# A change to a kernel

A Trainium2 kernel in raw Bass. Each change is traced through the code before it is run; then its result is given, and at the end why.

## The inputs

The reference program's inputs, by name, type and shape:

~~~text
x: float32 [4, 256, 256]
ctx_512: float32 [4, 256, 64]
L0_attn_q_kernel: float32 [256, 2048]
L0_attn_k_kernel: float32 [256, 512]
L0_attn_v_kernel: float32 [256, 512]
L0_attn_out_kernel: float32 [2048, 256]
L0_xattn_W_k: float32 [64, 64]
L0_xattn_b_k: float32 [64]
L0_xattn_ln_gamma: float32 [256]
L0_xattn_ln_beta: float32 [256]
L0_ffn_gate_w: float32 [256, 64]
L0_ffn_bias: float32 [64]
L0_ffn_w_gate: float32 [64, 256, 96]
L0_ffn_w_up: float32 [64, 256, 96]
L0_ffn_w_down: float32 [64, 96, 256]
L0_ffn_ws_gate: float32 [256, 96]
L0_ffn_ws_up: float32 [256, 96]
L0_ffn_ws_down: float32 [96, 256]
L1_attn_Wq: float32 [256, 1536]
L1_attn_Wk: float32 [256, 1536]
L1_attn_Wv: float32 [256, 384]
L1_attn_Wb: float32 [256, 12]
L1_attn_Wa: float32 [256, 12]
L1_attn_Wg: float32 [256, 384]
L1_attn_Wo: float32 [384, 256]
L1_attn_conv_wq: float32 [1536, 4]
L1_attn_conv_wk: float32 [1536, 4]
L1_attn_conv_wv: float32 [384, 4]
L1_attn_A_log: float32 [12]
L1_attn_dt_bias: float32 [12]
L1_attn_norm_w: float32 [32]
L1_xattn_Wq: float32 [2048, 256]
L1_xattn_w_kc_q: float32 [16, 128, 192]
L1_xattn_w_kc_kv: float32 [16, 128, 64]
L1_xattn_W_qr: float32 [16, 192, 64]
L1_xattn_W_kr: float32 [16, 64, 64]
L1_xattn_Wo: float32 [256, 2048]
L1_ffn_sim_matrix: float32 [256, 16]
L1_ffn_gates: float32 [16]
L1_ffn_q_proj: float32 [16, 256, 128]
L1_ffn_k_proj: float32 [16, 256, 128]
L1_ffn_v_proj: float32 [16, 256, 128]
L1_ffn_o_proj: float32 [16, 128, 256]
~~~

## The kernel

This version passes the check below. Parts that the changes do not touch are left out, as marked.

~~~python
from contextlib import ExitStack
import numpy as np
import concourse.bass as bass
from concourse import mybir
F32 = mybir.dt.float32
I32 = mybir.dt.int32
U32 = mybir.dt.uint32
ALU = mybir.AluOpType
ACT = mybir.ActivationFunctionType
AX = mybir.AxisListType.X
ds = bass.ds
P = 128
BATCH, SEQ, DIM, CTX = 4, 256, 256, 64
# ... lines 14 to 19 left out
M_E, M_K, M_F, M_GROUPS, M_KG, M_SCALE = 64, 6, 96, 8, 4, 2.5
M_CAP = 2 * (2 * 128 * M_K // M_E)
D_H, D_K, D_V, D_CONV = 12, 128, 32, 4
# ... lines 23 to 25 left out
def constants():
# ... lines 27 to 56 left out
    small = pair_table(CTX)
# ... lines 58 to 72 left out
    def c(self, name):
        off, n = self.at[name]
        return self.const[:, off:off + n]
# ... lines 76 to 82 left out
def clear_ended(nc):
    sems = [s for own in ENDED for s in own]
# ... lines 85 to 87 left out
def tools(nc, ctx, tag):
    own = []
    ctx.callback(lambda: ENDED.append(own))
    def sb(name, shape, dt=F32):
        return ctx.enter_context(nc.sbuf_tensor(f"{tag}_{name}", shape, dt))
    def ps(name, shape, dt=F32):
        return ctx.enter_context(nc.psum_tensor(f"{tag}_{name}", shape, dt))
    def sem(name):
        own.append(nc.alloc_semaphore(f"{tag}_{name}"))
        return own[-1]
    return sb, ps, sem
def window_attention(nc, env, cross, ew, lf, x_in, const_in, wq, wk, wv, wo):
# ... lines 100 to 105 left out
    TURNS = UN // 2
    START = sum(env.at[n][1] for n in ("ident", "a_cos", "a_sin", "a_mask"))
    with ExitStack() as ctx:
        sb, ps, sem = tools(nc, ctx, "wa")
# ... lines 110 to 132 left out
        with nc.Block() as block:
# ... lines 134 to 148 left out
            def _(pe):
# ... lines 150 to 157 left out
                with pe.Fori(0, A_KV) as g:
# ... lines 159 to 188 left out
                    def turn(j):
# ... lines 190 to 196 left out
                        bank = lg[:, 0, :] if j == TURNS - 1 else po[:, j % 2, :]
# ... lines 198 to 300 left out
            def _(act):
                credit(act, swapped, capped_done, exp_done, enc_copied)
                def swap_halves(g, n):
                    act.wait_ge(projected, done(g, PJ, n + 1))
                    act.wait_ge(sin_done, done(g, QCH, n - 1))
                    act.copy(swap[0:HALF, n % 2, :], q_bank[n % 4][HALF:P, :]).then_inc(swapped, 1)
                    act.copy(swap[HALF:P, n % 2, :], q_bank[n % 4][0:HALF, :]).then_inc(swapped, 1)
# ... lines 308 to 313 left out
                def copy_turned(g, j):
# ... lines 315 to 317 left out
                    bank = lg[:, 0, :] if j == TURNS - 1 else po[:, j % 2, :]
                    act.copy(encT[:, i:i + 2, SEQ * b:SEQ * b + SEQ], bank.rearrange("p (i t) -> p i t", i=2)).then_inc(enc_copied, 1)
                act.dma_start(env.const[:, 0:P], const_in[:, 0:P]).then_inc(ident_loaded, 16)
                act.dma_start(env.const[:, P:START], const_in[:, P:START]).then_inc(tables_loaded, 16)
                for th in range(2):
                    act.wait_ge(x_turned, 2 * th + 2)
                    act.copy(env.xT[:, 1, 512 * th:512 * th + 512], x_tp[th][1]).then_inc(x_high, 1)
# ... lines 325 to 342 left out
        sb, _, sem = tools(nc, ctx, "lf")
# ... lines 344 to 348 left out
        sb, _, sem = tools(nc, ctx, "cw")
# ... lines 350 to 363 left out
def cross_with_norms(nc, env, cross, ew, lf, latent_w, latent):
    SCALE, EPS, H = float(DIM) ** -0.5, 1e-6, TILES // 2
    RING = 4
    with ExitStack() as ctx:
        sb, ps, sem = tools(nc, ctx, "xc")
# ... lines 369 to 389 left out
        tile_ready, turned, o_done, o_copied, sim_done, shift_done = (
            sem(n) for n in ("tile_ready", "turned", "o_done", "o_copied", "sim_done", "shift_done"))
# ... lines 392 to 397 left out
        with nc.Block() as block:
# ... lines 399 to 414 left out
            def _(pe):
# ... lines 416 to 422 left out
                def turn(ready, bank, done_sem, th, kc):
# ... lines 424 to 428 left out
                def attend(c):
# ... lines 430 to 433 left out
                    mm.then_inc(o_done, 1)
# ... lines 435 to 456 left out
                for k in range(KC):
                    bank = kp[:, k, 0:384].rearrange("p (n c) -> p n c", n=3)
# ... lines 459 to 476 left out
            def _(act):
# ... lines 478 to 482 left out
                act.copy(kv[:], kt[:, 0, :].rearrange("p (t d) -> p t d", d=CTX)).then_inc(kv_copied, 1)
                for th in range(2):
                    act.wait_ge(turned, 2 * th + 2)
                    act.copy(env.xT[:, 1, 512 * th:512 * th + 512], tp[:, 2 * th + 1, :]).then_inc(copied[th], 1)
# ... lines 487 to 497 left out
                act.copy(kt2.rearrange("p (t d) -> p t d", d=CTX), kt[:, 1, :].rearrange("p (t d) -> p t d", d=CTX)).then_inc(l_kept, 1)
# ... lines 499 to 509 left out
                act.copy(m3[:, 2, CTX:P], kt[:, 0, 256 + CTX:384]).then_inc(l_copied, 1)
                act.wait_ge(mo_done, 1)
                act.copy(mo, kt[:, 1, 0:DIM]).then_inc(l_copied, 1)
                act.wait_ge(o_done, 2)
                for th in range(2):
                    act.wait_ge(turned2, 2 * th + 2)
                    act.copy(env.xT[:, 1, 512 * th:512 * th + 512], (kp, kt)[th][:, 1, :]).then_inc(copied2, 1)
                view = ew.x_rows.rearrange("(t p) c -> p t c", p=P)
                for n in range(2):
                    act.wait_ge(tile2_ready, H * n + H)
                    act.dma_start(view[:, H * n:H * n + H, :], env.x[:, H * n:H * n + H, :]).then_inc(ew.kept, 16)
            @block.vector
            def _(dve):
# ... lines 523 to 542 left out
                for c in range(2):
                    dve.wait_ge(o_done, c + 1)
# ... lines 545 to 574 left out
                dve.wait_ge(o_done, 2)
# ... lines 576 to 614 left out
class Experts:
    def __init__(self, nc, ctx, a, x_rows, placed):
        sb, _, sem = tools(nc, ctx, "mw")
# ... lines 618 to 623 left out
        self.router_loaded, self.shared_loaded, self.cleared, self.filled, self.kept = (
            sem(n) for n in ("router_loaded", "shared_loaded", "cleared", "filled", "kept"))
# ... lines 626 to 651 left out
def routed_experts(nc, env, ew, first, lf, latent_w, pairs):
    G, GE, NG = M_GROUPS, M_E // M_GROUPS, M_GROUPS4
    A, B = slice(0, M_CAP), slice(M_PAD, M_PAIR)
    with ExitStack() as ctx:
        sb, ps, sem = tools(nc, ctx, "me")
# ... lines 657 to 676 left out
        routed, scored, gate_done, up_done, s_silu, s_copied, s_done = (
            sem(n) for n in ("routed", "scored", "gate_done", "up_done", "s_silu", "s_copied", "s_done"))
# ... lines 679 to 700 left out
        both, rest, merged = sb("both", [M_E, 2 * M_CAP]), sb("rest", [M_E, 2 * M_CAP]), sb("merged", [M_E, M_CAP])
        half_listed, brought = sem("half_listed"), sem("brought")
        clear_ended(nc)
        with nc.Block() as block:
# ... lines 705 to 727 left out
            def _(pe):
# ... lines 729 to 739 left out
                def absorb_w(n):
# ... lines 741 to 748 left out
                    for k in range(KC):
                        bank = tp[:, k, 0:384].rearrange("p (n c) -> p n c", n=3)
# ... lines 751 to 780 left out
                pe.matmul(op[0:M_E, 1, 2 * M_E:2 * M_E + M_CAP], env.c("ident")[M_E:P, M_E:P], lists[M_E:P, :], start=True, stop=True).then_inc(brought, 1)
# ... lines 782 to 785 left out
                pe.transpose(op[:, 1, M_E:2 * M_E], tails[:].rearrange("e j s -> e (j s)"), env.c("ident")[0:M_E, 0:M_E]).then_inc(lists_turned, 1)
# ... lines 787 to 855 left out
                pe.wait_ge(s_done, 2)
# ... lines 857 to 883 left out
            def _(act):
# ... lines 885 to 889 left out
                for c in range(2):
                    act.wait_ge(up_done, c + 1)
                    act.copy(s_u[:, c, :], ht[0:M_F, c, :]).then_inc(s_copied, 1)
                act.wait_ge(pw_cleared, 1)
                for n in range(OTHERS):
# ... lines 895 to 898 left out
                    act.copy(pw[n % 2][:, 0:768].rearrange("p (k n) -> p k n", k=KC), tp[:, :, 0:384]).then_inc(wabs_kept, 1)
# ... lines 900 to 903 left out
                    act.copy(pw[n % 2][:, 1152:1408], ht[:, 1, 0:DIM]).then_inc(pw_kept, 1)
# ... lines 905 to 910 left out
                def keep(g):
                    act.wait_ge(heads_done, g + 1)
                    act.copy(ew.rows[:, 3 * (g // 2) + g % 2, :], op[:, 0, DIM * (g % 2):DIM * (g % 2) + DIM]).then_inc(heads_kept, 1)
                    if g % 2:
                        act.wait_ge(tails_done, g // 2 + 1)
                        act.copy(ew.rows[:, 3 * (g // 2) + 2, :], op[:, 1, 0:DIM]).then_inc(tails_kept, 1)
# ... lines 917 to 929 left out
                for th in range(2):
                    act.wait_ge(turned, 2 * th + 2)
                    act.copy(env.xT[:, 1, 512 * th:512 * th + 512], (hp, op)[th][:, 1, :]).then_inc(copied, 1)
            @block.vector
            def _(dve):
# ... lines 935 to 1004 left out
                for n, j, pick in ((0, 4, "m_head"), (1, 8, "m_tail")):
                    own = env.c(pick).rearrange("p (o j) -> p o j", o=1).to_broadcast([P, M_E // j, j])
# ... lines 1007 to 1018 left out
                for c in range(2):
                    dve.wait_ge(s_silu, c + 1)
                    dve.wait_ge(s_copied, c + 1)
                    dve.tensor_tensor(s_u[:, c, :], s_h[:, c, :], s_u[:, c, :], ALU.mult).then_inc(s_done, 1)
# ... lines 1023 to 1106 left out
            def _(pool):
# ... lines 1108 to 1115 left out
                pool.wait_ge(ew.kept, 32)
# ... lines 1117 to 1152 left out
D_N = D_H * D_V
# ... lines 1154 to 1156 left out
        sb, _, sem = tools(nc, ctx, "df")
# ... lines 1158 to 1171 left out
def delta_attention(nc, env, first, lf, latent, a, blk_a, blk_t, blk_tt):
    wq, wk = a["L1_attn_Wq"], a["L1_attn_Wk"]
    C, N8, H16 = 2, 2 * BATCH, 16
    LAG_LEVELS, LAG_CHAIN, LAG_NORM = 3, 4, 5
    EPS = 1e-6
    RINGS = dict(silu1=6, AT=4, PT=5, k0=5)
    heads = lambda i: i if 0 <= i < D_H else None
    with ExitStack() as ctx:
        sb, ps, sem = tools(nc, ctx, "dh")
# ... lines 1181 to 1185 left out
        silu1 = [sb(f"silu1_{q}", [P, 2, BATCH, P]) for q in range(RINGS["silu1"])]
# ... lines 1187 to 1192 left out
        AT = [sb(f"AT{q}", [P, N8, P]) for q in range(RINGS["AT"])]
        PT = [sb(f"PT{q}", [P, N8, P]) for q in range(RINGS["PT"])]
        k0 = [sb(f"k0_{q}", [P, BATCH, P]) for q in range(RINGS["k0"])]
        Ab, Tm, Tb, tmp = sb("Ab", [P, H16 * H16]), sb("Tm", [P, H16 * H16]), sb("Tb", [P, H16 * H16]), sb("tmp", [P, 64])
        TT = [sb(f"TT{q}", [P, N8, P]) for q in range(2)]
# ... lines 1198 to 1204 stand in the diff
        z, u_, s_, s2, poly, up2, soft = (sb(n, [P, TILES, D_H]) for n in ("z", "u", "s", "s2", "poly", "up2", "soft"))
        stats, mv, var, rstd, half = sb("stats", [P, TILES, 6]), sb("mv", [P, TILES, 2]), sb("var", [P, TILES]), sb("rstd", [P, TILES]), sb("half", [P, TILES])
        early = sb("early", [P, 1])
        vT = [lf.area[:, 512 * q:512 * q + 512].rearrange("p (b t) -> p b t", b=2) for q in range(4)]
        wo_s, wg_s, nw = sb("wo", [P, 3, DIM]), sb("wg", [P, KC, D_N]), sb("nw", [P, 1])
        osq, ms, orstd = sb("osq", [P, TILES, D_V]), sb("ms", [P, D_H, TILES]), sb("orstd", [P, D_H, TILES])
# ... lines 1211 to 1227 left out
        r_done, sol_done, dl0_done, de_done, s_done, o_done, s_copied, ks_done = (
            sem(n) for n in ("r_done", "sol_done", "dl0_done", "de_done", "s_done", "o_done", "s_copied", "ks_done"))
        o0_stored, r_scaled, r1_done, qs_done, ks_flat, ks_kept, dl1_done, or_done, o1_stored = (
            sem(n) for n in ("o0_stored", "r_scaled", "r1_done", "qs_done", "ks_flat", "ks_kept", "dl1_done", "or_done", "o1_stored"))
# ... lines 1232 to 1235 left out
            sem(n) for n in ("v_projected", "v_tapped", "v_conv", "v_silu", "v_turned", "v_copied"))
        o_squared, o_summed, o_small, o_rstd, o_normed = (sem(n) for n in ("o_squared", "o_summed", "o_small", "o_rstd", "o_normed"))
        gated, gate_silu, weighted, og_done, og_turned, og_copied, out_done, added = (
# ... lines 1239 to 1244 stand in the diff
            if value > 0:
                engine.wait_ge(s, value)
        by_cb = lambda h, x: par[:, h, x, :].rearrange("p (b c) -> p c b", c=C)
        spread = lambda x, n: x.rearrange("p (b o) -> p b o", o=1).to_broadcast([P, BATCH, n])
        chunk = lambda i, c: silu0[i % 2] if c == 0 else silu1[i % RINGS["silu1"]]
        LAST, PAIRS = D_H - 1, D_H // 2
        spaces = [(own[:], KS[:]), (decay[:, 0:2048 - 2 * P], decay[:, 2048 - 2 * P:])]
        cut = lambda x, lo, n, shape, **k: spaces[x == LAST][0][:, lo:lo + n].rearrange(shape, **k)
        x4, x5, x6 = (lambda l: cut(l, 0, 128, "p (t c) -> p t c", t=N8)), (lambda l: cut(l, 128, 256, "p (t c) -> p t c", t=N8)), (lambda l: cut(l, 384, 512, "p (t c) -> p t c", t=N8))
# ... lines 1254 to 1259 stand in the diff
        bank = lambda h: lv if h == LAST else bd
        small = lambda h, n, q=0: bank(h)[:, n, P * q:P * q + P].rearrange("p (b d) -> p b d", d=D_V)
        level_heads = lambda i: [i - LAG_LEVELS] if LAG_LEVELS <= i < D_H - 2 + LAG_LEVELS else [LAST - 1, LAST] if i == D_H - 2 + LAG_LEVELS else []
        chain_heads = lambda i: [i - LAG_CHAIN] if LAG_CHAIN <= i < D_H - 2 + LAG_CHAIN else [LAST - 1, LAST] if i == D_H - 2 + LAG_CHAIN else []
# ... lines 1264 to 1268 left out
        spare = [x[:].rearrange("p t (n i) -> p (t n i)", n=1) for x in (PT[3], PT[4], AT[3])]
# ... lines 1270 to 1273 left out
        with nc.Block() as block:
            @block.sync
            def _(sp):
                def weights(a):
                    need(sp, projected, 4 * (a - 1))
                    for m, src in enumerate((wk, wq)):
                        sp.dma_start(w[a % 2][:, m, :, :], src.rearrange("(k p) n -> p k n", p=P)[:, :, D_K * a:D_K * a + D_K]).then_inc(w_loaded[a % 2], 16)
                def blocks_out(i):
                    row = 64 * (i // 2 % 2) + 32 * (i % 2)
                    sp.wait_ge(a_done, 4 * i + 4)
                    for q in range(4):
                        part = slice(32 * q, 32 * q + 32)
                        dst = blk_a[row + 8 * q:row + 8 * q + 8, :].rearrange("t (s i) -> s t i", i=32)
                        sp.dma_start(dst, AT[i % RINGS["AT"]][part, :, part]).then_inc(at_out, 16)
                def solve_io(g):
                    rows = slice(64 * (g % 2), 64 * (g % 2) + 64)
                    sp.wait_ge(at_out, 128 * (g + 1))
                    need(sp, solve_step, STEPS * g)
# ... lines 1292 to 1295 left out
                    for q in range(2):
                        need(sp, u_in[q], 64 * (g - 1))
                        need(sp, tt_in[q], 64 * (g - 1))
# ... lines 1299 to 1310 left out
                def blocks_in(l):
                    row = 64 * (l // 2 % 2) + 32 * (l % 2)
                    sp.wait_ge(t_out, 32 * (l // 2 + 1))
                    need(sp, sol_done, 2 * (l - 1))
# ... lines 1315 to 1318 left out
                    for q in range(4):
                        part = slice(32 * q, 32 * q + 32)
                        src = blk_tt[row + 8 * q:row + 8 * q + 8, :].rearrange("t (c i) -> c t i", i=32)
                        sp.dma_start(TTs(l)[part, :, part], src).then_inc(tt_in[l % 2], 16)
# ... lines 1323 to 1326 left out
                for q in range(P // D_V):
                    sp.dma_start(nw[D_V * q:D_V * q + D_V, :], a["L1_attn_norm_w"].rearrange("(d o) -> d o", o=1)).then_inc(o_loaded, 16)
# ... lines 1329 to 1344 left out
            def _(pe):
# ... lines 1346 to 1466 left out
                def level4_x(l):
                    A, T = AT[l % RINGS["AT"]], Us(l)
# ... lines 1469 to 1473 left out
                    else:
                        need(pe, x6_copied, l)
# ... lines 1476 to 1481 left out
                def level4_y(l):
                    pe.wait_ge(x4_copied, l + 1)
                    pe.wait_ge(tt_in[l % 2], 64 * (l // 2 + 1))
                    if l < LAST:
                        need(pe, y6_copied, l)
                    out = levels(l)[:, 1, 0:P].rearrange("p (t c) -> p t c", c=16)
                    for t in range(N8):
                        for q in range(3):
                            at = slice(32 * q, 32 * q + 32)
                            mm = pe.matmul(out[at, t, :], TTs(l)[at, t, at], x4(l)[at, t, :], start=True, stop=True)
                    mm.then_inc(y4t_done, 1)
                    out = levels(l)[:, 0, P:2 * P].rearrange("p (t n) -> p t n", n=16)
                    for t in range(N8):
                        for q in range(4):
                            at = slice(32 * q, 32 * q + 32)
                            mm = pe.matmul(out[32 * q:32 * q + 16, t, :], x4(l)[at, t, :], TTs(l)[at, t, 32 * q + 16:32 * q + 32], start=True, stop=True)
                    mm.then_inc(y4_done, 1)
                def level5_x(l):
                    A, T = AT[l % RINGS["AT"]], Us(l)
# ... lines 1501 to 1507 left out
                def level5_y(l):
                    pe.wait_ge(x5_copied, 2 * l + 2)
                    out = levels(l)[:, 1, 0:SEQ].rearrange("p (t c) -> p t c", c=32)
                    for t in range(N8):
                        pe.matmul(out[32:64, t, :], TTs(l)[32:64, t, 32:64], x5(l)[32:64, t, :], start=True, stop=True)
                        pe.matmul(out[64:96, t, :], x5(l)[96:P, t, :], TTs(l)[96:P, t, 96:P], start=True, stop=True)
                        mm = pe.matmul(out[0:32, t, :], x5(l)[32:64, t, :], TTs(l)[32:64, t, 32:64], start=True, stop=True)
                    mm.then_inc(y5_done, 1)
                def level6_x(l):
                    pe.wait_ge(y5_copied, 3 * l + 3)
                    for t in range(N8):
                        mm = pe.matmul(levels(l)[64:P, 0, 64 * t:64 * t + 64], AT[l % RINGS["AT"]][0:64, t, 64:P], Us(l)[0:64, t, :], start=True, stop=True)
                    mm.then_inc(x6_done, 1)
                def level6_y(l):
                    pe.wait_ge(x6_copied, l + 1)
                    for t in range(N8):
                        mm = pe.matmul(levels(l)[0:64, 1, 64 * t:64 * t + 64], x6(l)[64:P, t, :], TTs(l)[64:P, t, 64:P], start=True, stop=True)
                    mm.then_inc(y6_done, 1)
                def solution(h, c):
                    if c == 0:
                        pe.wait_ge(r_done, h + 1)
# ... lines 1529 to 1559 stand in the diff
                        mm = pe.matmul(bank(h)[D_V * b:D_V * b + D_V, 0, 2 * P:4 * P].rearrange("p (m i) -> p m i", m=2), S(h)[:, b, :], chunk(h, 1)[:, :, b, :], start=True, stop=True)
                    mm.then_inc(ks_flat, 1)
                def turn_carried(h):
                    pe.wait_ge(ks_kept, h + 1)
                    for m in range(2):
                        mm = pe.transpose(bank(h)[:, 0, P * m:P * m + P], flat(h)[:, P * m:P * m + P], env.c("ident"))
                    mm.then_inc(ks_done, 1)
                for i in span:
                    a, b = heads(i + 1), heads(i)
                    news, olds, late, ends = v_units.get(i, ()), v_turns.get(i, ()), gates.get(i, ()), outs.get(i, ())
                    if b is not None:
                        turn(b, 0)
                        turn(b, 1)
                    if a is not None:
# ... lines 1574 to 1576 left out
                    for h in chain_heads(i):
                        solution(h, 0)
                    for l in level_heads(i):
                        level4_x(l)
                    for t in late[0:1]:
                        gate(t)
# ... lines 1583 to 1588 stand in the diff
                        turn_v(n)
                    for n in news[0:1]:
                        project_v(n)
# ... lines 1592 to 1595 left out
                    for h in chain_heads(i):
                        state(h)
                    for t in late[1:2]:
                        gate(t)
# ... lines 1600 to 1605 stand in the diff
                        within(h, 0)
                    for h in chain_heads(i):
                        carried(h)
                    for q in ends[0:1]:
                        out_pair(q)
                    for l in level_heads(i):
# ... lines 1612 to 1617 stand in the diff
                        turn_v(n)
                    for n in news[1:2]:
                        project_v(n)
# ... lines 1621 to 1624 left out
                    for h in chain_heads(i):
                        solution(h, 1)
                    for l in level_heads(i):
# ... lines 1628 to 1633 stand in the diff
                    for q in ends[1:2]:
                        out_pair(q)
                    for l in level_heads(i):
                        level6_y(l)
                    for h in chain_heads(i):
                        within(h, 1)
                    if i == -1:
                        decays()
# ... lines 1642 to 1647 stand in the diff
                for f in range(2):
                    out_last(f)
                for th in range(2):
# ... lines 1651 to 1656 stand in the diff
                def exp_decays():
                    act.wait_ge(dec_done, 1)
                    for n, at in enumerate((GAM_, END_)):
                        ins = act.activation(par[:, :, at, :], dec[:, n, :].rearrange("p (h t) -> p h t", t=TILES), ACT.Exp)
                    ins.then_inc(dec_exp, 1)
                def taps_v(n):
# ... lines 1663 to 1665 left out
                    need(act, v_conv, (D_CONV - 1) * (n - 1))
                    need(act, v_turned, n - 3)
# ... lines 1668 to 1675 left out
                def copy_v(n):
                    m, s = divmod(n, 2)
                    act.wait_ge(v_turned, n + 1)
                    act.copy(v[:, 4 * m:4 * m + 4, 4 * s:4 * s + 4, :], bd[:, n % 2, :].rearrange("p (t h d) -> p h t d", h=4, d=D_V)).then_inc(v_copied, 1)
# ... lines 1680 to 1684 left out
                def square_out(f):
                    act.wait_ge(o1_stored, f + 1)
                    need(act, o_summed, f)
                    act.activation(osq[:], v[:, f, :, :], ACT.Square).then_inc(o_squared, 1)
                def copy_out(q):
                    act.wait_ge(og_turned, q + 1)
                    need(act, out_done, q - 1)
                    act.copy(oT[q % 2][:], tp[:, 0 if q < 4 else q % 2, :].rearrange("p (m n) -> p m n", n=P)).then_inc(og_copied, 1)
# ... lines 1693 to 1699 left out
                def silu(a, n):
                    u, (m, s) = 4 * a + n, divmod(n, 2)
                    act.wait_ge(tapped, 3 * u + 3)
                    need(act, kk_done, 4 * (a - 1))
                    need(act, ks_done, a - RINGS["silu1"] + 1)
# ... lines 1705 to 1709 left out
                def copy_k0(i):
                    act.wait_ge(turned, 4 * i + 1)
                    need(act, s_done, i - RINGS["k0"] + 1)
                    act.copy(k0[i % RINGS["k0"]][:], tp[:, 0, :].rearrange("p (b n) -> p b n", b=BATCH)).then_inc(k0_copied, 1)
                def square(i, n):
                    act.wait_ge(turned, 4 * i + n + 1)
                    need(act, summed, 4 * i + n - 1)
# ... lines 1717 to 1722 left out
                def copy_y4(l):
                    act.wait_ge(y4_done, l + 1)
                    src = levels(l)[:, 0, P:2 * P].rearrange("p (t n) -> p t n", n=16)
                    for q in range(4):
                        rows = slice(32 * q, 32 * q + 16)
                        act.copy(TTs(l)[rows, :, 32 * q + 16:32 * q + 32], src[rows, :, :]).then_inc(tt4_copied, 1)
# ... lines 1729 to 1733 left out
                def copy_y5(l):
                    act.wait_ge(y5_done, l + 1)
                    src = levels(l)[:, 1, 0:SEQ].rearrange("p (t c) -> p t c", c=32)
                    act.copy(Us(l)[32:64, :, 0:32], src[32:64, :, :]).then_inc(y5_copied, 1)
                    act.copy(TTs(l)[64:96, :, 96:P], src[64:96, :, :]).then_inc(y5_copied, 1)
                    act.copy(TTs(l)[0:32, :, 32:64], src[0:32, :, :]).then_inc(y5_copied, 1)
# ... lines 1740 to 1742 left out
                def copy_y6(l):
                    act.wait_ge(y6_done, l + 1)
                    act.copy(TTs(l)[0:64, :, 64:P], levels(l)[0:64, 1, :].rearrange("p (t c) -> p t c", c=64)).then_inc(y6_copied, 1)
                def copy_state(h):
                    act.wait_ge(s_done, h + 1)
                    act.copy(S(h), small(h, 0)).then_inc(s_copied, 1)
                def last_blocks_in():
# ... lines 1750 to 1756 left out
                    for q in range(4):
                        part = slice(32 * q, 32 * q + 32)
                        src = blk_tt[row + 8 * q:row + 8 * q + 8, :].rearrange("t (c i) -> c t i", i=32)
                        act.dma_start(TTs(LAST)[part, :, part], src).then_inc(tt_in[LAST % 2], 16)
                def copy_xT(th):
                    act.wait_ge(x_turned, 2 * th + 2)
                    act.copy(env.xT[:, 1, 512 * th:512 * th + 512], (tp, lv)[th][:, 1, :]).then_inc(x_copied, 1)
                act.wait_ge(first.log_loaded, 32)
                act.activation(a_exp[:], a_log[:], ACT.Exp).then_inc(a_exp_done, 1)
                for i in span:
# ... lines 1767 to 1770 left out
                    if b is not None:
# ... lines 1772 to 1774 left out
                    if a is not None:
                        tap0(a, 0)
                    if i == -1:
                        act.wait_ge(z_done, 1)
                        act.activation(u_[:], u_[:], ACT.Exp, scale=-1.0).then_inc(u_done, 1)
# ... lines 1780 to 1785 stand in the diff
                        silu_gate(t)
                    if b is not None:
                        square(b, 2)
                        square(b, 3)
                    if a is not None:
                        tap0(a, 1)
                    for n in olds[0:1]:
                        copy_v(n)
                    if a is not None:
                        silu(a, 0)
# ... lines 1796 to 1801 stand in the diff
                    for q in ends[0:1]:
                        copy_out(q)
                    for t in late[1:2]:
# ... lines 1805 to 1810 stand in the diff
                        silu(a, 1)
                    for l in level_heads(i):
                        copy_y5(l)
                    if f is not None:
                        square_out(f)
                    if a is not None:
                        tap0(a, 2)
                    for n in olds[1:2]:
                        copy_v(n)
                    for t in late[2:3]:
# ... lines 1821 to 1826 stand in the diff
                        silu(a, 2)
                    for n in v_silus.get(i, ()):
                        silu_v(n)
                    for t in late[3:4]:
# ... lines 1831 to 1836 stand in the diff
                        exp(a, 0)
                        exp(a, 1)
                        act.activation(early[:], env.c("ident")[:, 0:1], ACT.Silu)
# ... lines 1840 to 1849 left out
            def _(dve):
# ... lines 1851 to 1874 left out
                def sum_out(f):
# ... lines 1876 to 1878 left out
                    dve.tensor_scalar(ms[:, f, :], ms[:, f, :], 1.0 / D_V, 1e-5, ALU.mult, ALU.add).then_inc(o_small, 1)
# ... lines 1880 to 1882 left out
                def gate_most(t):
                    dve.wait_ge(gate_silu, t + 1)
                    dve.wait_ge(o_normed, 8)
                    dve.tensor_tensor(og[:, t, 0:2 * P].rearrange("p (h d) -> p h d", d=D_V), v[:, 0:8, t, :], gates_[:, t, 0:2 * P].rearrange("p (h d) -> p h d", d=D_V), ALU.mult).then_inc(og_done, 1)
                last_view = lambda x, f: x[:, 4 * f:4 * f + 4, 2 * P:3 * P].rearrange("p t (h d) -> p t h d", d=D_V)
# ... lines 1888 to 1890 left out
                def scale_last(f):
                    dve.wait_ge(o_rstd, D_H)
                    dve.wait_ge(half_gated, f + 1)
                    by_row = orstd[:, 8:D_H, 4 * f:4 * f + 4].rearrange("p h (t o) -> p t h o", o=1).to_broadcast([P, 4, 4, D_V])
# ... lines 1895 to 1919 left out
                def taps(a, n):
                    u, (m, s) = 4 * a + n, divmod(n, 2)
                    src = pj[:, n % 2, :].rearrange("p (b t) -> p b t", t=SEQ)
                    dve.wait_ge(tap0_done, u + 1)
                    for j in range(1, D_CONV):
                        if j > 1:
                            dve.wait_ge(tapped, 3 * u + j - 1)
                        dst = acc[m][:, 2 * s:2 * s + 2, j:SEQ]
                        dve.scalar_tensor_tensor(dst, src[:, :, 0:SEQ - j], conv[:, a, m, D_CONV - 1 - j:D_CONV - j], dst, ALU.mult, ALU.add).then_inc(tapped, 1)
# ... lines 1929 to 1948 left out
                def weigh(i, u):
# ... lines 1950 to 1957 left out
                    need(dve, x6_done, i - RINGS["AT"] + 1)
                    dve.tensor_tensor(AT[i % RINGS["AT"]][:, at, :], src[:, :, 0, :], Eb[c][:, pair, :], ALU.mult).then_inc(a_done, 1)
                    need(dve, o_done, 2 * (i - RINGS["PT"] + 1))
                    dve.tensor_tensor(PT[i % RINGS["PT"]][:, at, :], src[:, :, 1, :], E[i % 2][c][:, pair, :], ALU.mult).then_inc(p_done, 1)
# ... lines 1962 to 1968 left out
                def first_delta(h):
                    dve.wait_ge(sol_done, h + LAST if h >= LAST - 1 else 2 * h + 1)
                    dve.tensor_tensor(DE(h), small(h, 1), spread(dend[:, h, :], D_V), ALU.mult).then_inc(de_done, 1)
                    dve.tensor_tensor(DL(h)[:, 0, :, :], small(h, 1), spread(d[:, h, 0:BATCH], D_V), ALU.mult).then_inc(dl0_done, 1)
                def first_out(h):
                    dve.wait_ge(o_done, h + LAST if h >= LAST - 1 else 2 * h + 1)
                    dve.wait_ge(pow_done, h + 1)
                    dve.tensor_tensor(v[:, h, 0:TILES:2, :], small(h, 1), spread(nrm[:, h, 1, 0:BATCH], D_V), ALU.mult).then_inc(o0_stored, 1)
                def second_rhs(h):
                    dve.wait_ge(ks_done, h + 1)
                    dve.tensor_tensor(R(h), small(h, 0, 0), spread(by_cb(h, GAM_)[:, 1, :], D_V), ALU.mult).then_inc(r_scaled, 1)
                    dve.wait_ge(gq_done, h + 1)
                    dve.tensor_tensor(QS(h), small(h, 0, 1), spread(gq[:, h, :], D_V), ALU.mult).then_inc(qs_done, 1)
                    dve.wait_ge(r_scaled, h + 1)
                    dve.tensor_tensor(R(h), r[h % 2][:, BATCH:N8, :], R(h), ALU.subtract).then_inc(r1_done, 1)
                def second_delta(h):
                    dve.wait_ge(sol_done, h + LAST + 2 if h >= LAST - 1 else 2 * h + 2)
                    dve.tensor_tensor(DL(h)[:, 1, :, :], small(h, 1), spread(d[:, h, BATCH:N8], D_V), ALU.mult).then_inc(dl1_done, 1)
                def second_out(h):
                    dve.wait_ge(o_done, h + LAST + 2 if h >= LAST - 1 else 2 * h + 2)
                    dve.tensor_tensor(OR(h), small(h, 0), spread(nrm[:, h, 1, BATCH:N8], D_V), ALU.mult).then_inc(or_done, 1)
# ... lines 1990 to 2010 left out
                for i in span:
                    a, b, f = heads(i + 1), heads(i), heads(i - LAG_NORM)
                    ends, tail = outs.get(i, ()), i == D_H
                    if b is not None:
# ... lines 2015 to 2024 stand in the diff
                        solve_last(0, 4)
                    if b is not None:
# ... lines 2027 to 2036 left out
                    if a is not None:
                        taps(a, 1)
                    if tail:
                        solve_last(4, 8)
                    for h in chain_heads(i):
                        first_out(h)
                    for h in chain_heads(i):
# ... lines 2044 to 2048 left out
                    if b is not None:
                        weigh(b, 0)
                        weigh(b, 1)
                    if f is not None:
# ... lines 2053 to 2055 left out
                    if a is not None:
                        taps(a, 2)
                    for h in chain_heads(i):
# ... lines 2059 to 2064 left out
                    if b is not None:
                        weigh(b, 2)
                        weigh(b, 3)
                    for h in chain_heads(i):
                        second_out(h)
                    if a is not None:
                        taps(a, 3)
# ... lines 2072 to 2086 left out
            def _(pool):
                all4 = lambda n: env.c(n).rearrange("p (o i) -> p o i", o=1).to_broadcast([P, BATCH, P])
                def scale_e(i, c):
                    pool.wait_ge(smalls, SM * i + 3)
                    pool.wait_ge(em_done, 2 * i + c + 1)
                    need(pool, a_done, 4 * (i - 1) + 2 * c + 2)
# ... lines 2093 to 2117 left out
                def rhs(l):
# ... lines 2119 to 2121 left out
                    pool.tensor_tensor(r[l % 2][:].rearrange("p (c b) d -> p c b d", c=C), v[:, l, :, :].rearrange("p (b c) d -> p c b d", c=C),
                                       nrm[:, l, 0, :].rearrange("p (c b o) -> p c b o", c=C, o=1).to_broadcast([P, C, BATCH, D_V]), ALU.mult).then_inc(r_done, 1)
# ... lines 2124 to 2145 left out
                def norm_out(f):
                    pool.wait_ge(o_rstd, f + 1)
                    pool.tensor_tensor(v[:, f, :, :], v[:, f, :, :], orstd[:, f, :].rearrange("p (t o) -> p t o", o=1).to_broadcast([P, TILES, D_V]), ALU.mult).then_inc(o_normed, 1)
# ... lines 2149 to 2157 left out
                for i in span:
# ... lines 2159 to 2168 left out
                    if i == D_H:
                        pool.wait_ge(x6_done, 9)
                        pool.memset(AT[0][:], 0.0).then_inc(recleared, 1)
                        pool.wait_ge(o_done, 16)
                        pool.memset(PT[2][:, :, 0:64], 0.0).then_inc(recleared, 1)
# ... lines 2174 to 2202 left out
def latent_and_mixture(nc, env, lf, a, latent, pairs, w_table, out):
# ... lines 2204 to 2208 left out
    LAST = PAIRS - 1
# ... lines 2210 to 2212 left out
    use = lambda c, x: F_E * c + x
    scaled_at = lambda c, x: use(c, x) - U + 1
    group_of = lambda c, x: [g for g, (lo, count) in enumerate(GROUPS[c]) if lo <= x < lo + count][0]
    with ExitStack() as ctx:
        sb, ps, sem = tools(nc, ctx, "la")
# ... lines 2218 to 2276 left out
        used, y_done, y_copied, y_step, scaled, acc_done, kept, k_kept, wo_loaded = (
            sem(n) for n in ("used", "y_done", "y_copied", "y_step", "scaled", "acc_done", "kept", "k_kept", "wo_loaded"))
        v_turned, v_copied, s_done, masked, s_max, s_nmax, s_exp, s_rec, s_normed, p_turned, p_copied, a_done, a_copied = (
            sem(n) for n in ("v_turned", "v_copied", "s_done", "masked", "s_max", "s_nmax", "s_exp", "s_rec", "s_normed", "p_turned", "p_copied", "a_done", "a_copied"))
        ae_done, o_done, o_added, o_stats_done, o_aggr, o_var_ready, o_rstd_ready, o_normed, out_stored = (
            sem(n) for n in ("ae_done", "o_done", "o_added", "o_stats_done", "o_aggr", "o_var_ready", "o_rstd_ready", "o_normed", "out_stored"))
        bank = lambda j, b: b % 2 if j == LAST else 0
        turn_bank = lambda j, a: a if j == LAST else 0
        clear_ended(nc)
        with nc.Block() as block:
            @block.sync
            def _(sp):
# ... lines 2289 to 2311 left out
                for n in range(SLOTS, 2 * F_E):
# ... lines 2313 to 2315 left out
                    if n == F_E + SLOTS - 1:
                        sp.wait_ge(kept, 3)
# ... lines 2318 to 2325 left out
            def _(pe):
# ... lines 2327 to 2525 left out
                def turn_values(c):
                    pe.wait_ge(kept, 3 + 2 * c)
# ... lines 2528 to 2532 left out
                def f_scores(b):
                    pe.wait_ge(kept, 3 + b // 2)
# ... lines 2535 to 2540 left out
                    pe.matmul(f_sc[:, P:3 * P], q[:, P:SEQ], k, start=True, stop=True).then_inc(s_done, 1)
# ... lines 2542 to 2556 left out
                def mix_out(t, half):
                    if half == 0:
# ... lines 2559 to 2564 left out
                        elif t < 4:
                            pe.wait_ge(kept, 4 if t == 1 else 5)
# ... lines 2567 to 2570 left out
                    if half:
                        mm.then_inc(o_done, 1)
# ... lines 2573 to 2617 left out
            def _(act):
                def copy_qc(i, c):
# ... lines 2620 to 2622 left out
                    act.copy(qc[:, i % 2, 512 * c:512 * c + 512], po).then_inc(qc_copied, 1)
# ... lines 2624 to 2633 left out
                def copy_eT(j, b, a):
# ... lines 2635 to 2638 left out
                    act.copy(eT[:, u % 2, a, :, :], tr[turn_bank(j, a)].rearrange("p (n l) -> p n l", n=4)).then_inc(eT_copied, 1)
# ... lines 2640 to 2672 left out
                def copy_y(n, m):
# ... lines 2674 to 2677 left out
                    act.copy(y[n][:, m, :], acc[0][m]).then_inc(y_copied, 1)
# ... lines 2679 to 2687 left out
                def copy_p(b):
# ... lines 2689 to 2691 left out
                    act.copy(pT[b % 2], f_tr[:, 0:3 * P]).then_inc(p_copied, 1)
                act.wait_ge(x_turned, 1)
                act.copy(env.xT[:, 1, 0:HALF], x_tp[0][1]).then_inc(x_copied, 1)
# ... lines 2695 to 2702 left out
                for k in range(KC):
                    act.copy(env.xT[:, k, HALF:TOKENS], x_tp[1][k]).then_inc(x_copied, 1)
# ... lines 2705 to 2709 left out
                act.copy(qkv[:, 1, HALF:TOKENS], acc[1][1]).then_inc(k_kept, 1)
# ... lines 2711 to 2715 left out
            def _(dve):
# ... lines 2717 to 2731 left out
                def maximum(j, b):
                    dve.wait_ge(sc_done, BATCH * j + b + 1)
                    dve.tensor_reduce(nmax[:, :, 2 * b:2 * b + 2], sc[bank(j, b)], AX, ALU.max, negate=True).then_inc(max_done, 1)
# ... lines 2735 to 2865 left out
                def keep_first_half():
                    dve.wait_ge(y_step, 5)
                    for m in range(3):
# ... lines 2869 to 2872 left out
                        dve.tensor_tensor(qkv[:, m, 0:HALF], acc[0][m], y[0][:, m, :], ALU.add).then_inc(kept, 1)
                def keep_second_half():
                    dve.wait_ge(acc_done, 3)
                    dve.tensor_copy(qkv[:, 0, HALF:TOKENS], acc[1][0]).then_inc(kept, 1)
                    dve.wait_ge(used, 2 * F_E)
                    dve.tensor_copy(qkv[:, 2, HALF:TOKENS], acc[1][2]).then_inc(kept, 1)
# ... lines 2879 to 2881 left out
                def f_mask(b):
                    mask = env.c("f_mask")
                    dve.wait_ge(s_done, b + 1)
# ... lines 2885 to 2904 left out
                def scale_attended(t):
                    c = t // H
                    dve.wait_ge(a_copied, t // 2 + 1)
                    if t >= RING:
                        dve.wait_ge(o_done, t - RING + 1)
                    dve.tensor_tensor(ae[t % RING], aT[:, P * t:P * t + P].rearrange("p (o t) -> p o t", o=1).to_broadcast([P, F_E, P]), wb[c][:, :, P * (t % H):P * (t % H) + P], ALU.mult).then_inc(ae_done, 1)
                def add_out(t):
                    dve.wait_ge(o_done, t + 1)
# ... lines 2913 to 3046 left out
        env = Env(nc, ctx, const_at)
# ... lines 3048 to 3095 left out
~~~

## The check

Each version is built for the chip and then run in the instruction-level simulator with its race detector on. The run must end, and the outputs must be finite and agree with the reference within bounds. A version can fail by a data race, a semaphore race, a deadlock, NaN or inf, wrong values, a read of memory that it has not written, or a refusal by the build. The simulator fills memory that was never written with NaN and refuses most reads of bytes that still belong to an earlier tile. The race detector takes semaphore waits and drains, with what follows from them, as order. Queue order serves between TensorE's matmuls and transposes, except in the row-tile case below; on another engine it does not order a compute instruction's write after an earlier compute instruction's read, whatever the distance. It also counts as data races, when nothing orders them, two engines on one PSUM bank and 32-partition quadrant, reads included; two matmuls from different row tiles of one tiling mode into one bank and quadrant; and two Pool instructions in which different Q7 cores both read or both write the same 16 partitions, the cores being counted from each operand's start partition. A wait on an engine's compute instruction covers its earlier compute instructions. Most reads of SBUF or PSUM bytes last written under another tensor's name are refused, padding included.

## Change 1, to the kernel above

~~~diff
--- before.py
+++ after.py
@@ -1198,7 +1198,7 @@
         U = [sb(f"U{q}", [P, N8, 64]) for q in range(2)]
         r = [sb(f"r{q}", [P, N8, D_V]) for q in range(2)]
         KS = sb("KS", [P, 2 * P])
-        own = sb("own", [P, 2048 - 2 * P])
+        own, fl = sb("own", [P, 2048 - 2 * P]), sb("fl", [P, 3 * P])
         v, par = sb("v", [P, D_H, TILES, D_V]), sb("par", [P, D_H, 4, TILES])
         wv, cw = sb("wv", [P, KC, D_N]), sb("cw", [P, 3, D_CONV])
         a_exp = sb("a_exp", [P, D_H])
@@ -1239,6 +1239,7 @@
             sem(n) for n in ("gated", "gate_silu", "weighted", "og_done", "og_turned", "og_copied", "out_done", "added"))
         stats_done, aggr_done, var_done, half_done, rstd_done, tile_ready, x_turned, x_copied = (
             sem(n) for n in ("stats_done", "aggr_done", "var_done", "half_done", "rstd_done", "tile_ready", "x_turned", "x_copied"))
+        flat_done, flat_kept = sem("flat_done"), sem("flat_kept")
         half_gated, half_scaled, recleared = sem("half_gated"), sem("half_scaled"), sem("recleared")
         SM, STEPS, NL = 5, 2 * (H16 - 1), 8
         def need(engine, s, value):
@@ -1254,6 +1255,11 @@
         DL = lambda h: cut(h, 896, 256, "p (c b d) -> p c b d", c=C, b=BATCH)
         DE, S, R, QS, OR = ((lambda h, lo=lo: cut(h, lo, 128, "p (b d) -> p b d", b=BATCH)) for lo in range(1152, 1792, 128))
         flat = lambda h: spaces[h == LAST][1]
+        SOL0, STATE, WITHIN0, SOL1, WITHIN1 = range(5)
+        FLAT_AT, KEPT_AT = (1, 2, 3, 1, 2), (0, 1, 2, 0, 2)
+        flat_out = lambda h, n: bank(h)[:, 1, P * FLAT_AT[n]:P * FLAT_AT[n] + P]
+        kept = lambda h, n: cut(LAST, P * KEPT_AT[n], P, "p (o n) -> p (o n)", o=1) if h == LAST else fl[:, P * KEPT_AT[n]:P * KEPT_AT[n] + P]
+        nth = lambda h, n: 5 * h + n + 1 if h < LAST - 1 else 5 * (LAST - 1) + 2 * n + (h - LAST + 1) + 1
         TTs = lambda l: AT[0] if l == LAST else TT[l % 2]
         Us = lambda l: PT[2][:, :, 0:64] if l == LAST else U[l % 2]
         levels = lambda l: pj if l == LAST else lv
@@ -1529,31 +1535,39 @@
                         pe.wait_ge(y6_copied, h + 1)
                         if h == 0:
                             pe.wait_ge(v_copied, 6)
-                        if h < LAST:
-                            need(pe, dl1_done, h)
                     else:
                         pe.wait_ge(r1_done, h + 1)
-                        pe.wait_ge(o0_stored, h + 1)
                     for b in range(BATCH):
                         rhs = r[h % 2][:, b, :] if c == 0 else R(h)[:, b, :]
-                        mm = pe.matmul(small(h, 1)[:, b, :], TTs(h)[:, BATCH * c + b, :], rhs, start=True, stop=True)
-                    mm.then_inc(sol_done, 1)
+                        mm = pe.matmul(flat_out(h, (SOL0, SOL1)[c])[D_V * b:D_V * b + D_V, :], rhs, TTs(h)[:, BATCH * c + b, :], start=True, stop=True)
+                    mm.then_inc(flat_done, 1)
+                def turn_solution(h, c):
+                    pe.wait_ge(flat_kept, nth(h, (SOL0, SOL1)[c]))
+                    if c == 1:
+                        pe.wait_ge(o0_stored, h + 1)
+                    elif h < LAST:
+                        need(pe, dl1_done, h)
+                    pe.transpose(bank(h)[:, 1, 0:P], kept(h, (SOL0, SOL1)[c]), env.c("ident")).then_inc(sol_done, 1)
                 def state(h):
                     pe.wait_ge(de_done, h + 1)
+                    for b in range(BATCH):
+                        mm = pe.matmul(flat_out(h, STATE)[D_V * b:D_V * b + D_V, :], DE(h)[:, b, :], k0[h % RINGS["k0"]][:, b, :], start=True, stop=True)
+                    mm.then_inc(flat_done, 1)
+                def turn_state(h):
+                    pe.wait_ge(flat_kept, nth(h, STATE))
                     if h < LAST:
                         need(pe, or_done, h)
+                    pe.transpose(bank(h)[:, 0, 0:P], kept(h, STATE), env.c("ident")).then_inc(s_done, 1)
+                def within(h, c):
+                    pe.wait_ge((dl0_done, dl1_done)[c], h + 1)
                     for b in range(BATCH):
-                        mm = pe.matmul(small(h, 0)[:, b, :], k0[h % RINGS["k0"]][:, b, :], DE(h)[:, b, :], start=True, stop=True)
-                    mm.then_inc(s_done, 1)
-                def within(h, c):
-                    if c == 0:
-                        pe.wait_ge(dl0_done, h + 1)
-                    else:
-                        pe.wait_ge(dl1_done, h + 1)
+                        mm = pe.matmul(flat_out(h, (WITHIN0, WITHIN1)[c])[D_V * b:D_V * b + D_V, :], DL(h)[:, c, b, :], PT[h % RINGS["PT"]][:, BATCH * c + b, :], start=True, stop=True)
+                    mm.then_inc(flat_done, 1)
+                def turn_within(h, c):
+                    pe.wait_ge(flat_kept, nth(h, (WITHIN0, WITHIN1)[c]))
+                    if c == 1:
                         pe.wait_ge(qs_done, h + 1)
-                    for b in range(BATCH):
-                        mm = pe.matmul(small(h, 1 - c)[:, b, :], PT[h % RINGS["PT"]][:, BATCH * c + b, :], DL(h)[:, c, b, :], start=True, stop=True)
-                    mm.then_inc(o_done, 1)
+                    pe.transpose(bank(h)[:, 1 - c, 0:P], kept(h, (WITHIN0, WITHIN1)[c]), env.c("ident")).then_inc(o_done, 1)
                 def carried(h):
                     pe.wait_ge(s_copied, h + 1)
                     for b in range(BATCH):
@@ -1583,6 +1597,8 @@
                     if b is not None:
                         turn(b, 2)
                         turn(b, 3)
+                    for h in chain_heads(i):
+                        turn_solution(h, 0)
                     if a is not None:
                         project(a, 1)
                     for n in olds[0:1]:
@@ -1600,6 +1616,8 @@
                     if b is not None:
                         k_products(b, 0)
                         k_products(b, 1)
+                    for h in chain_heads(i):
+                        turn_state(h)
                     for l in level_heads(i):
                         level5_x(l)
                     for h in chain_heads(i):
@@ -1612,6 +1630,8 @@
                         level5_y(l)
                     for h in chain_heads(i):
                         turn_carried(h)
+                    for h in chain_heads(i):
+                        turn_within(h, 0)
                     if a is not None:
                         project(a, 2)
                     for n in olds[1:2]:
@@ -1628,6 +1648,9 @@
                         level6_x(l)
                     if b is not None:
                         k_products(b, 2)
+                    for h in chain_heads(i):
+                        turn_solution(h, 1)
+                    if b is not None:
                         k_products(b, 3)
                     for t in late[3:4]:
                         gate(t)
@@ -1642,6 +1665,9 @@
                     if a is not None:
                         segment(a, 0)
                         segment(a, 1)
+                    for h in chain_heads(i):
+                        turn_within(h, 1)
+                    if a is not None:
                         project(a, 3)
                 for f in range(2):
                     turn_last(f)
@@ -1651,6 +1677,9 @@
                     turn_normed(th)
             @block.scalar
             def _(act):
+                def keep(h, n):
+                    act.wait_ge(flat_done, nth(h, n))
+                    act.copy(kept(h, n), flat_out(h, n)).then_inc(flat_kept, 1)
                 def keep_carried(h):
                     act.wait_ge(ks_flat, h + 1)
                     act.copy(flat(h), bank(h)[:, 0, 2 * P:4 * P]).then_inc(ks_kept, 1)
@@ -1780,6 +1809,8 @@
                         act.activation(par[:, :, B_, :], ab[:, :, 0:D_H].rearrange("p t h -> p h t"), ACT.Sigmoid).then_inc(beta_done, 1)
                     if b is not None:
                         silu(b, 3)
+                    for h in chain_heads(i):
+                        keep(h, SOL0)
                     for l in level_heads(i):
                         copy_x4(l)
                     for t in late[0:1]:
@@ -1796,6 +1827,8 @@
                     for l in level_heads(i):
                         copy_y4(l)
                     for h in chain_heads(i):
+                        keep(h, STATE)
+                    for h in chain_heads(i):
                         copy_state(h)
                     for n in news[0:1]:
                         taps_v(n)
@@ -1805,6 +1838,8 @@
                         silu_gate(t)
                     for l in level_heads(i):
                         copy_x5(l)
+                    for h in chain_heads(i):
+                        keep(h, WITHIN0)
                     for h in chain_heads(i):
                         keep_carried(h)
                     if a is not None:
@@ -1821,6 +1856,8 @@
                         silu_gate(t)
                     for q in ends[1:2]:
                         copy_out(q)
+                    for h in chain_heads(i):
+                        keep(h, SOL1)
                     for l in level_heads(i):
                         copy_x6(l)
                     if a is not None:
@@ -1831,6 +1868,8 @@
                         silu_gate(t)
                     for l in level_heads(i):
                         copy_y6(l)
+                    for h in chain_heads(i):
+                        keep(h, WITHIN1)
                     if i == -1:
                         exp_decays()
                     if a is not None:
@@ -2015,10 +2054,10 @@
                         sums(b, 0)
                         sums(b, 1)
                         scales_k(b)
+                    if a is not None:
+                        taps(a, 0)
                     for h in chain_heads(i):
                         first_delta(h)
-                    if a is not None:
-                        taps(a, 0)
                     if i == -1:
                         gate_size()
                     if tail:
~~~

### Trace

**Step 1. Hunks in order.**
- 1198: new SBUF tensor `fl` [P, 384], 1536 bytes per partition.
- 1239: new semaphores `flat_done`, `flat_kept`.
- 1254: `FLAT_AT`, `KEPT_AT`, `flat_out` (index 1 of `bank(h)`), `kept`, `nth`.
- 1529: `solution`, `state` and `within` now write `flat_out` and raise `flat_done`. The new `turn_*` transposes `kept` into `small`'s place and raises `sol_done`, `s_done` or `o_done`. The waits on `dl1_done`, `o0_stored`, `or_done` and `qs_done` move to the turns.
- 1583 to 1642: five turn calls placed in the PE loop.
- 1651 to 1831: `keep` on ACT and its five calls.
- 2015: on DVE, `taps(a, 0)` now precedes `first_delta`.

**Step 2. Do the shapes and operands hold?** `flat_out(h, n)[32b:32b+32, :]` takes `lhsT` = rhs [128, 32] and a moving operand of 128 columns, so the output is [32, 128]. Start partitions are 0, 32, 64, 96, and K is 128. These are column tiles of one row tile, so no row-tile clash arises. The transpose turns rows (b d) into columns (b d), matching `small`'s "p (b d)" view. `small(h, 1)` was solution b = T·rhs, and the flat form is its transpose. PE reads SBUF `kept`, and ACT copies fp32 from PSUM to SBUF, which is legal. Each bank index spans 512 fp32 = 2 KiB (`copy_v` views `bd[:, n % 2, :]` as 4·4·32), so every `flat_out` of a head shares one bank with `small(h, 1)`.

**Step 3. Do the counts match?** For h = 0, `nth` gives 1, 2, 3, 4, 5, and PE raises `flat_done` in the order solution 0, state, within 0, solution 1, within 1. For h = 5 they are 26 to 30. At i = 14 the heads are 10 and 11: SOL0 gives 51, 52, STATE 53, 54, WITHIN0 55, 56, SOL1 57, 58, WITHIN1 59, 60. PE loops over both heads per stage, and ACT's keeps run in the same order. The two sequences agree.

**Step 4. Slots of `kept`.** SOL0 and SOL1 share slot 0. `keep(h, SOL1)` waits `flat_done` from `solution(h, 1)`, later on PE than the transpose of slot 0, so that read is covered. WITHIN1 reuses slot 2 the same way. For head 11 the slots are `decay` columns 0 to 383, the x4 and x5 places; their matmuls in `level4_y` and `level5_y` come earlier on PE than `solution(11, 0)`. Every slot is written by `keep` before its turn reads it.

**Step 5. Does dropping `need(pe, dl1_done, h)` from `solution(h, 0)` expose bank 1?** `second_delta(h-1)` reads `small(h-1, 1)`. PE has already run `within(h-1, 1)`, which waits `dl1_done` at h. For h = 1 that is 1, reached before `solution(1, 0)` issues. Order remains.

**Step 6. Does dropping `o0_stored` from `solution(h, 1)` expose it?** `first_out(h)` reads `small(h, 1)`, and `solution(h, 1)` writes columns 128 to 255 of that bank after `r1_done`. `first_out` is printed in the DVE loop; the call of `second_rhs` lies in lines left out. If it follows, `r1_done` covers the earlier read. The printed lines leave that one open.

**Step 7. `state(h)` against `first_delta(h)`.** Previously `state` wrote `small(h, 0)`, index 0. It now writes `flat_out(h, STATE)` = `bank(h)[:, 1, 256:384]`, index 1. Its only wait is `pe.wait_ge(de_done, h + 1)`. DVE's `first_delta` has two instructions:
- `DE(h)` from `small(h, 1)`, raising `de_done`;
- `DL(h)[:, 0]` from `small(h, 1)`, raising `dl0_done`.

Both read `bank(h)[:, 1, 0:128]` on all 128 partitions. For h = 0, i = 4: PE passes `de_done` at 1 once the first has finished. The second may then be reading bd bank 1 while PE writes columns 256 to 383 of the same bank in quadrants 0 to 3. The columns differ, but the Trainium skill's PSUM page states that a collision goes by bank and quadrant, not by address.

**Step 8. Can anything else order them?** A closing wait would have to be met by `DL` or a later DVE instruction. `dl0_done` is first waited in `within(h, 0)`, after `state(h)`. On PE between `turn_solution(h, 0)` and `state(h)` stand `project(a, 1)`, `turn_v`, `project_v` and lines 1592 to 1595. `level4_y`'s printed waits are `x4_copied`, `tt_in` and `y6_copied`, none tied to `dl0_done`. The bodies of `project` and `project_v` are left out, but project 1 naturally needs bank space freed by earlier taps; `taps(a, 1)` stands later than `first_delta`, yet it needs this same projection. Moving `taps(a, 0)` ahead of `first_delta` removes another later DVE instruction that might have covered `DL`. ACT's `keep(h, STATE)` waits `flat_done` from `state`, which gives no order after `DL` either, so an ACT read of that bank also stands beside the DVE read. As far as the printed lines show, the pair is unordered for every head.

**Step 9. The remaining stages.** `within(h, 0)` waits `dl0_done`, so its write at columns 384 to 511 follows both reads. `within(h, 1)` waits `dl1_done`, after `second_delta`'s single read. `turn_state` and `turn_within(h, 1)` write index 0 after `or_done` and `qs_done` respectively; `carried` waits `s_copied`. The weak place is `state` alone.

**Step 10. Any cycle?** `keep(h, SOL0)` precedes `square(b, 2)` on ACT, while PE's `turn(b, 2)` precedes `turn_solution`; nothing printed loops. At SOL1, ACT runs `copy_out(q)` for `ends[1:2]` before `keep(h, SOL1)`. PE runs `turn_solution(h, 1)` before `out_pair(q)` of `ends[1:2]`. If `outs` has a second entry at an i with chain heads (12 to 14), and `out_pair(q)` is what raises `og_turned` to q + 1, they would wait on each other. Both `outs` and `out_pair` are left out, so this stays a possibility, and it lies at the tail.

**Step 11. Weighing.** The values appear algebraically right and the counters agree. The unordered pair of step 7 exists from head 0 on every schedule, since order is taken from waits rather than timing. A tail deadlock is possible but unproved and later. The forecast is a data race: PE's `state` write against DVE's `DL` read in index 1 of `bank(h)`, a PSUM bank conflict.

Verdict before the run: it fails with a data race (chance of passing: 7 in 100).

### Result

The version failed with a data race.

~~~text
PsumBankConflict: PSUM bank conflict (core 0): PE WRITE(dh_bd) and the earlier DVE READ(dh_bd) both use PSUM bank 7, partitions 0-31, and nothing orders them: the earlier instruction is DVE instruction #781 and engine PE is only synchronized with DVE instructions through #780.
Prior Instruction I-8551 : DVE TensorTensor out=[dt.float32@dh_own_set+896:[[1792, 128], [1, 128]]] in=[dt.float32@dh_bd_set+512:[[1024, 128], [1, 128]], dt.float32@dh_d_set:[[96, 128], [1, 4], [0, 32]]] op=AluOpType.mult  update:S[dh_dl0_done]++1
Current Instruction I-4410 :  PE Matmult wait:S[dh_de_done]>=1 out=[dt.float32@dh_bd_set+768:[[1024, 32], [1, 128]]] in=[dt.float32@dh_k0_0_set:[[512, 128], [1, 128]], dt.float32@dh_own_set+1152:[[1792, 128], [1, 32]]] start_tensor_calc=True stop_tensor_calc=True tile_size=(128, 32) tile_position=(0, 0) 
~~~

## Trying a fix

Step 7 found it: PE I-4410 in `state(0)` waits only `dh_de_done`>=1, DVE #780, while I-8551 (#781), the `dh_dl0_done` instruction, still reads `dh_bd` bank 7. `state` must wait for `dl0_done`; that wait also covers the earlier `DE` write.

~~~diff
--- before.py
+++ after.py
@@ -1550,5 +1550,5 @@
                     pe.transpose(bank(h)[:, 1, 0:P], kept(h, (SOL0, SOL1)[c]), env.c("ident")).then_inc(sol_done, 1)
                 def state(h):
-                    pe.wait_ge(de_done, h + 1)
+                    pe.wait_ge(dl0_done, h + 1)
                     for b in range(BATCH):
                         mm = pe.matmul(flat_out(h, STATE)[D_V * b:D_V * b + D_V, :], DE(h)[:, b, :], k0[h % RINGS["k0"]][:, b, :], start=True, stop=True)
~~~

`dl0_done` rises once per head, directly after `de_done` on DVE and with no wait between, so count h + 1 covers both reads of `small(h, 1)` and adds no cycle. The other printed writes to this bank follow `flat_kept`, `dl0_done`, `dl1_done` or `r1_done`. Two risks remain in left-out lines: whether `second_rhs` follows `first_out`, and whether `copy_out` before `keep(h, SOL1)` deadlocks in the tail. A pass is likelier. Chance of passing: 77 in 100.

The patched version passed the check.

The run confirms that `dl0_done` in `state` closes the conflict and that neither risk in the left-out lines stops the simulator; the patched version was not run on a chip. The patch cures the fault and gives up only the overlap of `state` with the `DL` read. One correction: `solution(0, 0)` follows none of the four listed counts; its waits are `r_done`, `y6_copied` and "pe.wait_ge(v_copied, 6)". The printed lines show no other place to mend.

## Why change 1 failed

The deciding rule is stated by the check and by the Trainium skill's PSUM page: two engines conflict by bank and 32-partition quadrant, not by column. Before the change `state` wrote `small(h, 0)`, in the other bank, so it needed no wait for the `DL` read; for heads 1 to 10 it waited for `or_done` besides `de_done`. That page reports wrong data for colliding readers and status 1004, so a chip would be harmed whenever the two overlap (not run).

The trace in hindsight. The forecast was right, and steps 7 and 9 decided it. Step 8's "might have covered `DL`" for the moved `taps(a, 0)` is a guess, and its "unordered for every head" rests partly on left-out bodies; the message shows head 0 only. The ACT read in `keep(h, STATE)`, which step 8 sets beside the DVE read, is ordered in the patched version too, since it waits for `state`. Step 6's doubt stayed live, because `solution(h, 1)` still runs without `o0_stored`, and the pass settles it for the simulator. Step 10's possible cycle lies in placements that the patch leaves alone; the patched version ran to its end, so that doubt is settled there as well.

To carry over. When a matmul's output moves to another bank of PSUM or to other columns of one, list every read and write by other engines in that bank and the quadrants that the matmul writes. Check that each is ordered before or after the matmul, not just the read that produced the operand.
